# A change to a kernel

A Trainium2 kernel in raw Bass. Each change is traced through the code before it is run; then its result is given, and at the end why.

## The inputs

From the reference program:

~~~python
kernel_name = 'mk_audio_tower_d1_tok_audfeat512_r4_ddf76b'
~~~

The reference program's inputs, by name, type and shape:

~~~text
x: float32 [128, 750, 64]
L0_tok_w_off: float32 [32, 64, 16]
L0_tok_b_off: float32 [32]
L0_tok_w_def: float32 [128, 64, 16]
L0_tok_b_def: float32 [128]
L0_tok_cls_token: float32 [1, 1, 128]
L0_attn_Wq: float32 [128, 128]
L0_attn_Wk: float32 [128, 128]
L0_attn_Wv: float32 [128, 128]
L0_attn_W1: float32 [16, 256]
L0_attn_b1: float32 [16]
L0_attn_W2: float32 [1, 16]
L0_attn_b2: float32 [1]
L0_ffn_gate_w: float32 [8, 128]
L0_ffn_w1: float32 [8, 128, 128]
L0_ffn_b1: float32 [8, 128]
L0_ffn_w2: float32 [8, 128, 128]
L0_ffn_b2: float32 [8, 128]
L0_ffn_sw1: float32 [128, 128]
L0_ffn_sb1: float32 [128]
L0_ffn_sw2: float32 [128, 128]
L0_ffn_sb2: float32 [128]
~~~

## The kernel

This version passes the check below. Parts that the changes do not touch are left out, as marked.

~~~python
import concourse.bass as bass
from concourse import mybir
from contextlib import ExitStack
B, L, C = 128, 750, 64
K = 16
W = L // K
D = 128
S = W + 1
NB = 8
GB = 6
UNITS = B // NB
FULLER = (0, 4, 8, 12)
LP = 768
WP = LP // K
NG = 4
BP = NB // 2
GP = GB // 2
WG = WP // 16
NBLK = BP * WG
GBLK = GP * WG
XCOLS = 32 * NBLK
GCOLS = 32 * GBLK
TOK = GCOLS + 2 * W
COLS = NB * S
KP = K // 2
CH = LP // 128
HW = W * NG
RCOLS = 32 * WG
H = 16
E = 8
RT = 94
RN = COLS // RT
OBLK = -(-COLS // 32)
OLAST = COLS - 32 * (OBLK - 1)
QG = 6
QH = 4 * QG
EPS = 1e-5
ROUND = 8388608.0
TINY = 2.0 ** -126
CONSTS = [
# ... lines 41 to 48 left out
NFIRST = 7
AHEAD = {"m": 0, "e": 0, "r": -1, "f": -2, "g": -2, "d": -2, "c": 1, "b": 1, "n": 1, "h": 2, "k": 1, "a": 3, "p": 3,
         "q": 3, "y": 3, "t": 4, "x": 4}
SHIFTED = {
# ... lines 53 to 57 left out
ORDER = {
# ... lines 59 to 66 left out
ORDERS = {}
def wait(eng, sem, n):
    if isinstance(n, int) and n <= 0:
        return
    eng.wait_ge(sem, n)
class Chain:
    def __init__(self, eng, sem):
        self.eng, self.sem, self.n = eng, sem, 0
    def __call__(self, ins):
        ins.then_inc(self.sem, 1)
        self.n += 1
        self.eng.wait_ge(self.sem, self.n)
def audio_tower(nc, x, consts, rows, pw, pwx, est, out):
    fp32, bf16, i32 = mybir.dt.float32, mybir.dt.bfloat16, mybir.dt.int32
    ALU, ACT, AX = mybir.AluOpType, mybir.ActivationFunctionType, mybir.AxisListType
    ctx = ExitStack()
    with ctx:
        def sb(name, shape, dt=fp32):
            return ctx.enter_context(nc.sbuf_tensor(name, shape, dt))
        def sem(name):
            return ctx.enter_context(nc.semaphore(name))
        TH = sb("TH", [128, S, S])
        THf = TH[:, :, :].rearrange("p k q -> p (k q)")
        staged = {"sel": THf[0:72, 0:E * 128], "b2rep": THf[0:72, E * 128:E * 128 + 128]}
        b2r = THf[0:72, E * 128 + 128:E * 128 + 256]
        cs = {name: staged[name] if name in staged else sb("c_" + name, shape) for name, shape in CONSTS}
        ident, center = cs["ident"], cs["center"]
        wof = cs["wof"][:, :].rearrange("p (k o) -> p k o", o=32)
        wdef = cs["wdef"][:, :].rearrange("p (k d) -> p k d", d=D)
        w1e = cs["w1e"][:, :].rearrange("p (e f) -> p e f", f=128)
        w2e = cs["w2e"][:, :].rearrange("p (e f) -> p e f", f=128)
        base = cs["base"][:, :].rearrange("p (t n) -> p t n", n=4)
        identb = sb("identb", [128, 128], bf16)
        selb = sb("selb", [72, E, 128], bf16)
        b2t = [sb(f"b2t{i}", [72, 128], bf16) for i in range(3)]
        b2s = sb("b2s", [72, 128], bf16)
        spread = sb("spread", [128, 128])
        mean1 = sb("mean1", [128, 1])
        tables = sb("tables", [128, 1])
        scoreB = sb("scoreB", [128, 128])
        w1pad = sb("w1pad", [128, 2, 2, 32])
        w2blk = sb("w2blk", [128, 32])
        pe_b = sb("pe_b", [128, S])
        cls_pe = sb("cls_pe", [128, 1])
        xt = sb("xt", [128, NBLK, 4 * C])
        XT = sb("XT", [128, KP, XCOLS])
        off4 = sb("off4", [128, XCOLS])
        rowx, roww = (off4[:, 2 * RCOLS * i:2 * RCOLS * i + 2 * RCOLS].rearrange("p (e c) -> p e c", c=RCOLS) for i in range(2))
        offT = sb("offT", [128, NBLK, 32])
        px = sb("px", [128, GBLK, 4])
# ... lines 117 to 122 left out
        G = [sb(f"G{p}", [128, GBLK * 4, 2 * C]) for p in range(2)]
        VAL = sb("VAL", [128, WG * 4, C])
        VT = sb("VT", [128, KP, GCOLS + 2 * W])
        PXB = [sb(f"PXB{p}", [128, NG * WP * 8]) for p in range(2)]
        WYB = [sb(f"WYB{p}", [128, WP * 8]) for p in range(2)]
        XN = [sb(f"XN{p}", [128, 2, CH * C]) for p in range(2)]
        HT = [sb(f"HT{p}", [128, CH // 2, NG, HW]) for p in range(2)]
        h0 = [sb(f"h0{p}", [128, NB, S]) for p in range(2)]
        SQHC = sb("SQHC", [128, 2 * COLS])
        SQ = [SQHC[:, 0:COLS], sb("SQ1", [128, COLS])[:, :]]
        HC = [SQHC[:, COLS:2 * COLS], sb("HC1", [128, COLS])[:, :]]
        EST = SQHC[:, 0:2 * QG * S].rearrange("p (a n) -> p a n", a=2)
        Z = sb("Z", [128, NB, 64])
        XNE = sb("XNE", [128, 2, CH * C])
        PXE = sb("PXE", [128, NG * WP * 8])
        WYE = sb("WYE", [128, WP * 8])
        Z2 = [sb(f"Z2{p}", [128, COLS]) for p in range(2)]
        var = sb("var", [RT, RN])
        nt_ = sb("nt_", [RT, RN])
        ry = sb("ry", [RT, RN])
        ishift = sb("ishift", [RT, RN], i32)
        diag = [sb(f"diag{i}", [RT, RN, RT]) for i in range(2)]
        Y = sb("Y", [128, NB, S])
        V = sb("V", [128, NB // 2, 128])
        hq = sb("hq", [128, S])
        SC = sb("SC", [S, NB, 64])
        smx = sb("smx", [S, NB])
        ssum = sb("ssum", [S, NB])
        sinv = sb("sinv", [S, NB])
        PT = sb("PT", [128, NB // 2, 2 * S])
        h1 = [sb(f"h1{p}", [128, COLS]) for p in range(2)]
        lg = sb("lg", [RT, RN, E])
        eg = sb("eg", [RT, RN, E])
        gmx = sb("gmx", [RT, RN])
# ... lines 157 to 167 left out
        HS = sb("HS", [128, 32 * OBLK])
        HE = [sb(f"HE{i}", [128, COLS]) for i in range(4)]
        GE = [sb(f"GE{i}", [128, COLS]) for i in range(4)]
        h2 = HS
        OUTS = [sb(f"OUTS{p}", [128, OBLK, 32]) for p in range(2)]
        bank = [ctx.enter_context(nc.psum_tensor(f"bank{i}", [128, 512], fp32)) for i in range(8)]
        bank3b = bank[3][:, :].bitcast(bf16)
        awp = bank[1][:, 384:384 + GBLK * 8].rearrange("p (k s) -> p k s", s=2)
        HCB, LNB = (6, 5), (7, 5)
        def cols(t):
            return bank[t][:, 0:COLS]
        const_in, zeroed, psum_zeroed, setup_psum, setup_mats, dve_consts = (
# ... lines 180 to 185 left out
        gathered = [[sem(f"gathered{p}{j}") for j in range(GP)] for p in range(2)]
        xn_in, px_in, wy_in, out_done = ([sem(f"{n}{p}") for p in range(2)] for n in ("xn_in", "px_in", "wy_in", "out_done"))
        pw_out = sem("pw_out")
        x_turned, off_full, off_ready, ot_full, ot_read, idx_ready, pw_ready, rest_ready, e_ready = (
            sem(n) for n in ("x_turned", "off_full", "off_ready", "ot_full", "ot_read", "idx_ready", "pw_ready", "rest_ready", "e_ready"))
        nw_abs, e_abs = sem("nw_abs"), sem("e_abs")
        rowx_ready, roww_abs = sem("rowx_ready"), sem("roww_abs")
        off_first, off_first_ready, ot_first, ot_first_read, idx_first = (
            sem(n) for n in ("off_first", "off_first_ready", "ot_first", "ot_first_read", "idx_first"))
        g_free, vt_ready, tok_full, h0_ready = (sem(n) for n in ("g_free", "vt_ready", "tok_full", "h0_ready"))
        abs_ready, hat_ready, dense_full, dense_read = (
            sem(n) for n in ("abs_ready", "hat_ready", "dense_full", "dense_read"))
        hc_full, sq_ready, hc_ready, var_full, diag_ready, rstd_full, z_ready = (
            [sem(f"{n}{i}") for i in range(2)] for n in ("hc_full", "sq_ready", "hc_ready", "var_full", "diag_ready", "rstd_full", "z_ready"))
        hqk_full, y_full, y_ready, v_full, v_ready, add_ready, th_ready = (
            sem(n) for n in ("hqk_full", "y_full", "y_ready", "v_full", "v_ready", "add_ready", "th_ready"))
        s_full, sc_ready, exp_ready, p_ready, pt_full, pt_ready, av_full, h1_ready = (
            sem(n) for n in ("s_full", "sc_ready", "exp_ready", "p_ready", "pt_full",
                             "pt_ready", "av_full", "h1_ready"))
        gl_full, lg_ready, gexp_ready, c_ready, ct_full, ct_ready = (
            sem(n) for n in ("gl_full", "lg_ready", "gexp_ready", "c_ready", "ct_full", "ct_ready"))
        up_full, he_ready, cb_full, ge_ready, down_done, yacc_full, h2_ready, outs_ready = (
            sem(n) for n in ("up_full", "he_ready", "cb_full", "ge_ready", "down_done", "yacc_full", "h2_ready",
                             "outs_ready"))
        passed = sem("passed")
        dve_chain, act_chain = sem("dve_chain"), sem("act_chain")
        def load_first(eng, parts):
            for bp in parts:
                src = x[bass.ds(2 * bp, 2), :].rearrange("b (t w g n) -> g w b t n", t=WG, w=16, g=NG)
                for g in range(NG):
                    eng.dma_start(xt[32 * g:32 * g + 32, WG * bp:WG * bp + WG, :], src[g]).then_inc(x_in[bp], 16)
        def fuller_before(u):
            return sum(f < u for f in FULLER)
        def dense_before(u):
            return 2 * u + 2 * fuller_before(u)
        def later(u):
            return WG if u == 0 else 0
        def steps(engine, pieces, first, last):
            for s in range(first, last):
                for name in ORDERS.get(s, ORDER)[engine]:
                    u = s + SHIFTED[engine].get(name, AHEAD[name[0]])
                    if name in pieces and 0 <= u < UNITS:
                        pieces[name](u // 2, u % 2)
        block = ctx.enter_context(nc.Block())
        @block.sync
        def _(sp):
            def load_x(m, h):
                u = 2 * m + h
                for bp in range(BP):
                    if not (isinstance(m, int) and u == 0):
                        sp.wait_ge(x_turned, 4 * (u - 1) + bp + 1)
                    src = x[bass.ds(NB * u + 2 * bp, 2), :].rearrange(
                        "b (t w g n) -> g w b t n", t=WG, w=16, g=NG)
                    for g in range(NG):
                        sp.dma_start(xt[32 * g:32 * g + 32, WG * bp:WG * bp + WG, :], src[g]).then_inc(x_in[bp], 16)
            def next_x(m, h):
                if not (isinstance(m, int) and 2 * m + h < 1):
                    load_x(m, h)
# ... lines 244 to 258 left out
            def spread_positions(m, h):
                u = 2 * m + h
                sp.wait_ge(pw_out, 8 * 16 * (u + 1))
                sp.dma_start(PXB[h][:, :], pw[bass.ds(u, 1), 1].broadcast_to([128, NG * WP * 8])).then_inc(px_in[h], 16)
                wy = pw[bass.ds(u, 1), 0].rearrange("a (g n) -> g a n", g=NG)
                for g in range(NG):
                    sp.dma_start(WYB[h][32 * g:32 * g + 32, :], wy[g].broadcast_to([32, WP * 8])).then_inc(wy_in[h], 16)
                if u in FULLER:
                    v = fuller_before(u)
                    sp.wait_ge(pwx_out, 8 * 16 * (v + 1))
                    if v:
                        sp.wait_ge(dense_read, dense_before(FULLER[v - 1] + 1))
                    sp.dma_start(PXE[:, :], pwx[v:v + 1, 1].broadcast_to([128, NG * WP * 8])).then_inc(pxx_in, 16)
                    wy = pwx[v:v + 1, 0].rearrange("a (g n) -> g a n", g=NG)
                    for g in range(NG):
                        sp.dma_start(WYE[32 * g:32 * g + 32, :], wy[g].broadcast_to([32, WP * 8])).then_inc(wyx_in, 16)
            def load_rows(m, h):
                u = 2 * m + h
                if not (isinstance(m, int) and m == 0):
                    sp.wait_ge(dense_read, dense_before(u - 1))
                sp.dma_start(XN[h][:, :, :], x[bass.ds(NB * u + GB, 2), :].rearrange(
                    "b (p n) -> p b n", p=128)).then_inc(xn_in[h], 16)
                if u in FULLER:
                    v = fuller_before(u)
                    if v:
                        sp.wait_ge(dense_read, dense_before(FULLER[v - 1] + 1))
                    sp.dma_start(XNE[:, :, :], x[NB * u + GB - 2:NB * u + GB, :].rearrange(
                        "b (p n) -> p b n", p=128)).then_inc(xnx_in, 16)
            def write_estimate(a):
                def piece(m, h):
                    u = 2 * m + h
                    sp.wait_ge(est_ready, 2 * u + a + 1)
                    dst = est[bass.ds(u, 1), a].rearrange("u g p k -> p (u g) k")
                    sp.dma_start(dst, EST[0:128:4, a, :].rearrange("p (g k) -> p g k", k=S)).then_inc(est_out, 16)
                return piece
            def read_estimate(m, h):
                u = 2 * m + h
                src = est[bass.ds(u, 1)].rearrange("u a g (j b) k -> (u a g j) (b k)", j=4)
                sp.wait_ge(est_out, 2 * 16 * (u + 1))
                sp.dma_start(SC[:, :, 0:S], src[0:S, 0:COLS].rearrange("q (b k) -> q b k", k=S)).then_inc(est_in, 16)
            def store(m, h):
                u = 2 * m + h
                sp.wait_ge(outs_ready, u + 1)
                dst = out[bass.ds(COLS * u, 32 * (OBLK - 1)), :].rearrange("(k i) (g j) -> g i k j", i=32, g=4)
                end = out[bass.ds(COLS * u + 32 * (OBLK - 1), OLAST), :].rearrange("i (g j) -> g i j", g=4)
                for g in range(4):
                    sp.dma_start(dst[g], OUTS[h][32 * g:32 * g + 32, 0:OBLK - 1, :]).then_inc(out_done[h], 16)
                    sp.dma_start(end[g], OUTS[h][32 * g:32 * g + OLAST, OBLK - 1, :]).then_inc(out_done[h], 16)
# ... lines 307 to 314 left out
        @block.gpsimd
        def _(pool):
            for name, _s in CONSTS[1:NFIRST]:
                pool.dma_start(cs[name][:, :], consts[name]).then_inc(first_in, 16)
            pool.dma_start(ident[:, :], consts["ident"]).then_inc(ident_in, 16)
            pool.memset(w2blk[:, :], 0.0).then_inc(zeroed, 1)
            pool.memset(w1pad[:, :, :, :], 0.0).then_inc(zeroed, 1)
            pool.memset(PT[:, :, :], 0.0).then_inc(zeroed, 1)
            pool.memset(Z[:, :, :], 0.0).then_inc(zeroed, 1)
            pool.memset(SC[:, :, :], 0.0).then_inc(zeroed, 1)
            pool.memset(HS[:, :], 0.0).then_inc(zeroed, 1)
            pool.memset(VT[:, :, GCOLS - 4:GCOLS], 0.0).then_inc(zeroed, 1)
            pool.memset(spread[:, :], 0.375).then_inc(zeroed, 1)
            pool.memset(mean1[:, :], 1.0 / D).then_inc(zeroed, 1)
            def gathers(m, h):
                u = 2 * m + h
                for bp in range(GP - 1 if u in FULLER else GP):
                    if u == 0 and bp == 0:
                        pool.wait_ge(idx_first, 1)
                    else:
                        pool.wait_ge(idx_ready, u + 1)
                    if not (isinstance(m, int) and m == 0):
                        pool.wait_ge(g_free, GP * u - 5 + bp)
                    pool.sem_inc(passed, 1)
                    for k in range(4 * WG):
                        col = 4 * WG * bp + k
                        pool.indirect_dma_start(
                            out=G[h][:, col, :], out_offset=None, in_=x.rearrange("b (l c) -> (b l) c", c=C),
                            in_offset=bass.IndirectOffsetOnAxis(ap=idx[h][:, col:col + 1], axis=0),
                        ).then_inc(gathered[h][bp], 16)
# ... lines 345 to 347 left out
        def _(act):
            chain = Chain(act, act_chain)
            load_first(act, (1, 3))
            def offsets_out(m, h):
                u = 2 * m + h
                wait(act, ot_full, u)
                act.wait_ge(off_full, u + 1)
                wait(act, pw_out, 8 * 16 * u)
                wait(act, pwx_out, 8 * 16 * fuller_before(u))
                c = 32 * later(u)
                act.activation(off4[:, c:XCOLS], bank[0][:, c:XCOLS], ACT.Identity, bias=cs["boff"][:, 0:1]).then_inc(off_ready, 1)
            def first_offsets_out():
                act.wait_ge(off_first, 1)
                act.activation(off4[:, 0:32 * WG], bank[5][:, 0:32 * WG], ACT.Identity,
                               bias=cs["boff"][:, 0:1]).then_inc(off_first_ready, 1)
            def row_hats(m, h):
# ... lines 364 to 376 left out
                for i in range(2):
                    act.activation(e01[h][:, :, :, i], rest[:, :, :], ACT.Abs, bias=float(i)).then_inc(e_abs, 1)
                act.wait_ge(e_abs, 2 * u + 2)
                e = e01[h][:, :, :, :].rearrange("p t n s -> p (t n s)")
                act.activation(e, e, ACT.Relu, bias=1.0, scale=-1.0).then_inc(e_ready, 1)
            def hats(b, half):
# ... lines 383 to 397 left out
                def values(m, h):
                    u = 2 * m + h
                    if b >= 2 and u not in FULLER:
                        return
                    act.wait_ge(abs_ready, 3 * (2 * (dense_before(u) + b) + half + 1))
                    rows_ = HT[half][:, :, :, :].rearrange("p c g n -> p (c g n)")
                    act.activation(rows_, rows_, ACT.Relu, bias=1.0, scale=-1.0).then_inc(hat_ready, 1)
                return distances, values
            def squares(ln):
                def piece(m, h):
                    act.wait_ge(hc_full[ln], 2 * m + h + 1)
                    act.activation(SQ[ln], cols(HCB[ln]), ACT.Square).then_inc(sq_ready[ln], 1)
                    act.activation(HC[ln], cols(HCB[ln]), ACT.Copy).then_inc(hc_ready[ln], 1)
                return piece
            def value_rows(m, h):
                u = 2 * m + h
                act.wait_ge(v_full, u + 1)
                wait(act, av_full, u)
                act.activation(V[:, :, :], bank[7][:, :].rearrange("p (b n) -> p b n", n=128), ACT.Copy).then_inc(v_ready, 1)
            def hidden_tanh(u, half):
                act.wait_ge(add_ready, 2 * u + half + 1)
                q0, q1 = (0, QH) if half == 0 else (QH, S)
                act.activation(TH[:, q0:q1, :], TH[:, q0:q1, :], ACT.Tanh).then_inc(th_ready, 1)
            def m3(m, h):
                u = 2 * m + h
                act.wait_ge(y_full, u + 1)
                act.activation(Y[:, :, :].rearrange("p b s -> p (b s)"), cols(7), ACT.Copy).then_inc(y_ready, 1)
            def m4(m, h):
                u = 2 * m + h
                hidden_tanh(u, 0)
            def m5(m, h):
                hidden_tanh(2 * m + h, 1)
            def estimates(a):
                def piece(m, h):
                    act.wait_ge(est_full, 2 * (2 * m + h) + a + 1)
                    act.activation(EST[:, a, :], bank[7][:, 0:QG * S], ACT.Copy).then_inc(est_ready, 1)
                return piece
            def m6(m, h):
                act.wait_ge(sc_ready, 2 * m + h + 1)
                for b in range(NB):
                    ins = act.activation(SC[:, b, 0:S], SC[:, b, 0:S], ACT.Exp, bias=smx[:, b:b + 1],
                                         accum_out=ssum[:, b:b + 1])
                ins.then_inc(exp_ready, 1)
            def m7(m, h):
                act.wait_ge(pt_full, 2 * m + h + 1)
                for i in range(2):
                    ins = act.activation(PT[64 * i:64 * i + 64, :, S * i:S * i + S],
                                         bank[5][64 * i:64 * i + 64, 0:NB // 2 * S].rearrange("p (b s) -> p b s", s=S), ACT.Copy)
                ins.then_inc(pt_ready, 1)
            def m12(m, h):
                act.wait_ge(lg_ready, 2 * m + h + 1)
                act.activation(eg[:, :, :], lg[:, :, :], ACT.Exp).then_inc(gexp_ready, 1)
            def gc(m, h):
                u = 2 * m + h
                act.wait_ge(ct_full, u + 1)
                act.activation(cT[:, :], bank3b[0:72, 0:COLS], ACT.Copy).then_inc(ct_ready, 1)
            def shared_hidden(m, h):
                u = 2 * m + h
                act.wait_ge(up_full, 9 * u + 1)
                wait(act, outs_ready, u)
                act.activation(HS[:, 0:COLS], cols(2), ACT.Relu, bias=cs["fb1"][:, E:E + 1]).then_inc(he_ready, 1)
            def hidden(e):
                def piece(m, h):
                    u = 2 * m + h
                    act.wait_ge(up_full, 9 * u + e + 2)
                    wait(act, ge_ready, 8 * u + e - 3)
                    act.activation(HE[e % 4][:, :], cols(2), ACT.Relu, bias=cs["fb1"][:, e:e + 1]).then_inc(he_ready, 1)
                return piece
            act.wait_ge(zeroed, 9)
            act.activation(tables[:, :], mean1[:, :], ACT.Copy)
            act.wait_ge(psum_zeroed, 1)
            act.wait_ge(lneg_in, 16)
            pieces = {"m0": squares(0), "m3": m3, "m41": value_rows, "m4": m4, "m5": m5, "m51": estimates(0), "m52": estimates(1),
                      "r6": m6, "r7": m7, "r9": squares(1), "r12": m12,
                      "gc": gc, "fs": shared_hidden, "a3": offsets_out, "a4": row_hats}
            pieces.update({f"{'hkkk'[b]}{4 * max(b - 1, 0) + 2 * half + i}": hats(b, half)[i]
                           for b in range(4) for half in range(2) for i in range(2)})
            pieces.update({f"f{e}": hidden(e) for e in range(E)})
            first_offsets_out()
            steps("scalar", pieces, -3, -2)
            for name, _s in CONSTS[NFIRST + 1:]:
                act.dma_start(cs[name][:, :], consts[name]).then_inc(const_in, 16)
            act.wait_ge(zeroed, 1)
            for b in range(NB):
                act.dma_start(w2blk[H * b:H * b + H, 4 * b:4 * b + 1], rows["w2col"]).then_inc(blk_in, 16)
            steps("scalar", pieces, -2, 0)
            act.wait_ge(psum_zeroed, 8)
            act.wait_ge(setup_psum, 3)
            act.activation(scoreB[:, :], bank[2][:, 0:128], ACT.Copy, scale=float(D) ** -0.5).then_inc(setup_mats, 1)
            act.wait_ge(zeroed, 9)
            for qk in range(2):
                for par in range(2):
                    act.activation(w1pad[:, qk, par, H * par:H * par + H], bank[3 + qk][:, 0:H], ACT.Copy).then_inc(setup_mats, 1)
            steps("scalar", pieces, 0, UNITS + 2)
        @block.vector
        def _(dve):
# ... lines 494 to 499 left out
            def turn_x(bp):
                def piece(m, h):
                    u = 2 * m + h
                    dve.wait_ge(x_in[bp], 16 * NG * (u + 1))
                    if bp == 0:
                        wait(dve, off_full, u)
                    dve.transpose(XT[:, :, 96 * bp:96 * bp + 96].rearrange("p q (t i) -> p t q i", i=32),
                                  xt[:, WG * bp:WG * bp + WG, :].rearrange("p t (q i) -> p t q i", i=32)).then_inc(x_turned, 1)
                return piece
            def stage_a(m, h):
# ... lines 510 to 518 left out
                dve.tensor_tensor(rowx[:, first:2, :],
                                  bank[0][:, XCOLS - RCOLS * (2 - first):XCOLS].rearrange("p (e c) -> p e c", c=RCOLS),
                                  cs["rowadd"][:, :].unsqueeze(1).broadcast_to([128, 2 - first, RCOLS]),
                                  ALU.add).then_inc(rowx_ready, 1)
                places(u, a, GBLK, idx_ready, rest_ready)
                dve.wait_ge(idx_ready, u + 1)
                chain(dve.tensor_scalar(rowb[:, :], rowb[:, :], float(NB * LP), None, ALU.add))
            def places(u, a, z, placed, rested):
# ... lines 527 to 531 left out
                dve.tensor_tensor(idx[h][:, 4 * a:4 * z].rearrange("p (t n) -> p t n", n=4), rrg,
                                  rowb[:, a:z].unsqueeze(2).broadcast_to([128, z - a, 4]), ALU.add).then_inc(placed, 1)
                wait(dve, e_abs, 2 * u)
                ins = dve.scalar_tensor_tensor(rest[:, a:z, :], rrg, ROUND, pxg, ALU.subtract, ALU.subtract)
                if rested:
                    ins.then_inc(rested, 1)
                else:
                    chain(ins)
            def first_places():
                dve.wait_ge(ot_first, 1)
                dve.transpose(offT[:, 0:WG, :].rearrange("p t r -> p (t r)"), bank[5][:, 0:32 * WG]).then_inc(ot_first_read, 1)
                dve.wait_ge(ot_first_read, 1)
                places(0, 0, WG, idx_first, None)
            def rstd(ln):
                def piece(m, h):
                    dve.wait_ge(var_full[ln], 2 * m + h + 1)
                    chain(dve.tensor_scalar(var[:, :], bank[LNB[ln]][0:RT, COLS:COLS + RN], EPS, None, ALU.add))
                    chain(dve.tensor_scalar(ishift[:, :], var[:, :].bitcast(i32), 1, None, ALU.logical_shift_right))
                    chain(dve.tensor_scalar(ry[:, :].bitcast(i32), ishift[:, :], -1.0, float(0x5F1FFFF9), ALU.mult, ALU.add))
                    chain(dve.scalar_tensor_tensor(nt_[:, :], ry[:, :], -0.703952253, ry[:, :], ALU.mult, ALU.mult))
                    chain(dve.tensor_tensor(nt_[:, :], nt_[:, :], var[:, :], ALU.mult))
                    chain(dve.scalar_tensor_tensor(ry[:, :], nt_[:, :], 1.68191391, ry[:, :], ALU.add, ALU.mult))
                    chain(dve.tensor_tensor(nt_[:, :], ry[:, :], ry[:, :], ALU.mult))
                    chain(dve.tensor_tensor(nt_[:, :], nt_[:, :], var[:, :], ALU.mult))
                    chain(dve.scalar_tensor_tensor(nt_[:, :], nt_[:, :], -10.0 / 3.0, nt_[:, :], ALU.add, ALU.mult))
                    chain(dve.scalar_tensor_tensor(ry[:, :], nt_[:, :], 5.0, ry[:, :], ALU.add, ALU.mult))
                    dve.tensor_tensor(diag[ln][:, :, :], ident[0:RT, 0:RT].unsqueeze(1).broadcast_to([RT, RN, RT]),
                                      ry[:, :].unsqueeze(2).broadcast_to([RT, RN, RT]), ALU.mult).then_inc(diag_ready[ln], 1)
                return piece
            def normalize(ln):
                def piece(m, h):
                    dve.wait_ge(rstd_full[ln], 2 * m + h + 1)
                    dve.wait_ge(hc_ready[ln], 2 * m + h + 1)
                    if ln:
                        dve.tensor_tensor(Z2[h][:, :], HC[1], cols(5), ALU.mult).then_inc(z_ready[1], 1)
                    else:
                        dve.tensor_tensor(Z[:, :, 0:S], HC[0].rearrange("p (b s) -> p b s", b=NB),
                                          cols(7).rearrange("p (b s) -> p b s", b=NB), ALU.mult).then_inc(z_ready[0], 1)
                return piece
            def combine(bp):
                def piece(m, h):
                    u = 2 * m + h
                    if bp == GP - 1 and u in FULLER:
                        return
                    if bp == 0:
                        dve.wait_ge(e_ready, u + 1)
                        chain(dve.tensor_tensor(awp.rearrange("p (t n) s -> p t n s", n=4), e01[h][:, :, :, :],
                                                nw[h][:, :, :].unsqueeze(3).broadcast_to([128, GBLK, 4, 2]), ALU.mult))
                    skipped = sum(f <= u and f % 2 == h for f in FULLER) if bp == GP - 1 else 0
                    dve.wait_ge(gathered[h][bp], 16 * 4 * WG * (m + 1 - skipped))
                    k0 = 4 * WG * bp
                    n = 4 * WG
                    pairs = G[h][:, k0:k0 + n, :].rearrange("p k (s c) -> p k s c", s=2)
                    chain(dve.tensor_tensor(pairs, pairs, awp[:, k0:k0 + n, :].unsqueeze(3).broadcast_to([128, n, 2, C]), ALU.mult))
                    dve.tensor_tensor(VAL[:, :, :], pairs[:, :, 0, :], pairs[:, :, 1, :], ALU.add).then_inc(g_free, 1)
                    dve.wait_ge(g_free, GP * u + bp + 1)
                    if bp == 0:
                        wait(dve, tok_full, u)
                    dve.transpose(VT[:, :, 96 * bp:96 * bp + 96].rearrange("p q (t i) -> p t q i", i=32),
                                  VAL[:, :, :].rearrange("p (t n) (c i) -> p t (n c) i", t=WG, i=32)).then_inc(vt_ready, 1)
                return piece
            def dense_out(b):
                def piece(m, h):
                    u = 2 * m + h
                    if b >= 2 and u not in FULLER:
                        return
                    dve.wait_ge(dense_full, 2 * (dense_before(u) + b + 1))
                    got = bank[0][:, 0:2 * HW].rearrange("p (c n w) -> p c n w", c=2, n=4)
                    if b < 2:
                        dve.wait_ge(wy_in[h], 16 * NG * (m + 1))
                        dst = VT[:, :, GCOLS + W * b:GCOLS + W * b + W].rearrange("p (n c) w -> p c n w", c=2)
                        src = WYB[h][:, :]
                    else:
                        dve.wait_ge(wyx_in, 16 * NG * (fuller_before(u) + 1))
                        dst = VT[:, :, GCOLS - 96:GCOLS].rearrange("p (n c) (w i) -> p c n i w", c=2, i=2)[:, :, :, b - 2, 0:W]
                        src = WYE[:, :]
                    wait(dve, tok_full, u)
                    wy = src.rearrange("p (n w i) -> p i n w", n=4, i=2)[:, b % 2, :, 0:W]
                    for c in range(2):
                        ins = dve.tensor_tensor(dst[:, c], got[:, c], wy, ALU.mult)
                    ins.then_inc(dense_read, 1)
                    if b == 3:
                        dve.wait_ge(dense_read, dense_before(u + 1))
                        dve.sem_inc(g_free, 1)
                        dve.sem_inc(vt_ready, 1)
                return piece
            def b3(m, h):
                dve.wait_ge(tok_full, 2 * m + h + 1)
                got = bank[0][:, 0:GCOLS].rearrange("p (a w i) -> p a i w", a=GP, i=2)
                dst = h0[h][:, 0:GB, 1:S].rearrange("p (a i) w -> p a i w", i=2)
                for a in range(GP):
                    dve.tensor_tensor(dst[:, a], got[:, a, :, 0:W], pe_b[:, 1:S].unsqueeze(1).broadcast_to([128, 2, W]), ALU.add)
                dve.tensor_tensor(h0[h][:, GB:NB, 1:S], bank[0][:, GCOLS:TOK].rearrange("p (b w) -> p b w", b=2),
                                  pe_b[:, 1:S].unsqueeze(1).broadcast_to([128, 2, W]), ALU.add).then_inc(h0_ready, 1)
            def m3(m, h):
                dve.wait_ge(hqk_full, 2 * m + h + 1)
                chain(dve.tensor_scalar(hq[:, :], bank[6][:, 0:S], cs["b1h"][:, 0:1], None, ALU.add))
                pair_sums(0)
            def pair_sums(half):
                q0, q1 = (0, QH) if half == 0 else (QH, S)
                dve.tensor_tensor(TH[:, q0:q1, :], hq[:, q0:q1].unsqueeze(2).broadcast_to([128, q1 - q0, S]),
                                  bank[6][:, S:2 * S].unsqueeze(1).broadcast_to([128, q1 - q0, S]), ALU.add).then_inc(add_ready, 1)
            def m4(m, h):
                pair_sums(1)
            def m6(m, h):
                dve.wait_ge(s_full, 2 * m + h + 1)
                sc = bank[6][0:S, 0:COLS].rearrange("p (b s) -> p b s", b=NB)
                dve.wait_ge(est_in, 16 * (2 * m + h + 1))
                chain(dve.scalar_tensor_tensor(SC[:, :, 0:S], sc, cs["b2col"][0:S, 0:1], SC[:, :, 0:S], ALU.add, ALU.add))
                dve.tensor_reduce(smx[:, :], SC[:, :, 0:S], AX.X, ALU.max, negate=True).then_inc(sc_ready, 1)
            def m7(m, h):
                dve.wait_ge(exp_ready, 2 * m + h + 1)
                chain(dve.reciprocal(sinv[:, :], ssum[:, :]))
                dve.tensor_tensor(SC[:, :, 0:S], SC[:, :, 0:S], sinv[:, :].unsqueeze(2).broadcast_to([S, NB, S]),
                                  ALU.mult).then_inc(p_ready, 1)
            def m8(m, h):
                dve.wait_ge(av_full, 2 * m + h + 1)
                dve.tensor_tensor(h1[h][:, :], cols(5), h0[h][:, :, :].rearrange("p b s -> p (b s)"), ALU.add).then_inc(h1_ready, 1)
            def m12(m, h):
                u = 2 * m + h
                dve.wait_ge(gl_full, u + 1)
                glv = bank[5][0:RT, 0:RN * E].rearrange("p (t e) -> p t e", e=E)
                chain(dve.reduce_max(gmx[:, :], glv, AX.X))
                dve.tensor_tensor(lg[:, :, :], glv, gmx[:, :].unsqueeze(2).broadcast_to([RT, RN, E]),
                                  ALU.subtract).then_inc(lg_ready, 1)
            def m13(m, h):
                other = lg[:, :, :].unsqueeze(2).broadcast_to([RT, RN, E, E])
                own = lg[:, :, :].unsqueeze(3).broadcast_to([RT, RN, E, E])
                dve.wait_ge(lg_ready, 2 * m + h + 1)
                chain(dve.tensor_tensor(gt[:, :, :, :], other, own, ALU.subtract))
                gtv = gt[:, :, :, :].rearrange("p t i j -> p t (i j)")
                chain(dve.tensor_tensor(gtv, gtv, least[:, :].unsqueeze(1).broadcast_to([RT, RN, E * E]), ALU.is_ge))
                chain(dve.reduce_sum(rank[:, :, :], gt[:, :, :, :], AX.X))
# ... lines 665 to 673 left out
                def thrice(t):
                    return t[:, :, :].unsqueeze(2).broadcast_to([RT, RN, 3, E])
# ... lines 676 to 679 left out
            def weighted(e):
                def piece(m, h):
                    u = 2 * m + h
                    dve.wait_ge(he_ready, 9 * u + e + 2)
                    dve.wait_ge(cb_full, 8 * u + e + 1)
                    wait(dve, down_done, 9 * u + e - (2 if e >= 4 else 3))
                    dve.tensor_tensor(GE[e % 4][:, :], HE[e % 4][:, :], cols(3), ALU.mult).then_inc(ge_ready, 1)
                return piece
            def d8(m, h):
                dve.wait_ge(yacc_full, 2 * m + h + 1)
                dve.scalar_tensor_tensor(h2[:, 0:COLS], cols(4), cs["sb2"][:, 0:1], h1[h][:, :], ALU.add, ALU.add).then_inc(h2_ready, 1)
            def d9(m, h):
                u = 2 * m + h
                dve.wait_ge(h2_ready, u + 1)
                if not (isinstance(m, int) and m == 0):
                    dve.wait_ge(out_done[h], 8 * 16 * m)
                dve.transpose(OUTS[h][:, :, :].rearrange("p k j -> p (k j)"), h2[:, :]).then_inc(outs_ready, 1)
# ... lines 697 to 732 left out
        def _(pe):
            def b3(m, h):
                u = 2 * m + h
                if u == 0:
                    pe.wait_ge(const_in, 16 * (len(CONSTS) - NFIRST - 1))
                pe.wait_ge(vt_ready, GP * (u + 1))
                pe.wait_ge(dense_read, dense_before(u + 1))
                for q in range(KP):
                    mm = pe.matmul(bank[0][:, 0:TOK], wdef[:, q, :], VT[:, q, :], start=(q == 0), stop=(q == KP - 1))
                mm.then_inc(tok_full, 1)
            def a3(m, h):
                u = 2 * m + h
                if isinstance(m, int) and u < 2:
                    wait(pe, rowx_ready, u)
                else:
                    pe.wait_ge(h0_ready, u - 1)
                pe.wait_ge(x_turned, 4 * (u + 1))
                offsets(bank[0], 32 * later(u), XCOLS).then_inc(off_full, 1)
            def offsets(psum, c, z):
                for r in range(2):
                    for g in range(4):
                        q = 4 * r + g
                        mm = pe.matmul(psum[32 * g:32 * g + 32, c:z], wof[:, q, :], XT[:, q, c:z],
                                       start=(r == 0), stop=(r == 1), skip_group_check=True)
                return mm
            def a4(m, h):
                u = 2 * m + h
                c = 32 * later(u)
                pe.wait_ge(off_ready, u + 1)
                pe.matmul(bank[0][:, c:XCOLS], cs["selm"][:, :], off4[:, c:XCOLS], start=True, stop=True).then_inc(ot_full, 1)
            def first_places():
                pe.wait_ge(x_turned, 1)
                offsets(bank[5], 0, 32 * WG).then_inc(off_first, 1)
                pe.wait_ge(off_first_ready, 1)
                pe.matmul(bank[5][:, 0:32 * WG], cs["selm"][:, :], off4[:, 0:32 * WG], start=True, stop=True).then_inc(ot_first, 1)
            def dense(b, half):
                def piece(m, h):
                    u = 2 * m + h
                    if b >= 2 and u not in FULLER:
                        return
                    rows_, bb = (XN[h], b) if b < 2 else (XNE, b - 2)
                    if half == 0:
                        if b:
                            pe.wait_ge(dense_read, dense_before(u) + b)
                        elif u >= UNITS - 1:
                            pe.wait_ge(h0_ready, u)
                        else:
                            pe.wait_ge(rowx_ready, u + 2)
                        if b < 2:
                            pe.wait_ge(xn_in[h], 16 * (m + 1))
                        else:
                            pe.wait_ge(xnx_in, 16 * (fuller_before(u) + 1))
                    pe.wait_ge(hat_ready, 2 * (dense_before(u) + b) + half + 1)
                    for c in range(2):
                        for k in range(CH // 2):
                            ch = CH // 2 * half + k
                            for g in range(NG):
                                mm = pe.matmul(bank[0][32 * g:32 * g + 32, HW * c:HW * c + HW],
                                               rows_[:, bb, C * ch + 32 * c:C * ch + 32 * c + 32], HT[half][:, k, g, :],
                                               start=(c == 0 and ch == 0), stop=(ch == CH - 1), skip_group_check=True)
                    mm.then_inc(dense_full, 1)
                return piece
            def centered(ln):
                def piece(m, h):
                    u = 2 * m + h
                    if ln:
                        pe.wait_ge(h1_ready, u + 1)
                        src = h1[h][:, :]
                    else:
                        wait(pe, sc_ready, u)
                        pe.wait_ge(h0_ready, u + 1)
                        src = h0[h][:, :, :].rearrange("p b s -> p (b s)")
                    pe.matmul(cols(HCB[ln]), center[:, :], src, start=True, stop=True).then_inc(hc_full[ln], 1)
                return piece
            def variance(ln):
                def piece(m, h):
                    u = 2 * m + h
                    if ln:
                        pe.wait_ge(hc_ready[1], u + 1)
                    else:
                        wait(pe, est_ready, 2 * u)
                    pe.wait_ge(sq_ready[ln], u + 1)
                    for t in range(RN):
                        mm = pe.matmul(bank[LNB[ln]][0:RT, COLS + t:COLS + t + 1], SQ[ln][:, RT * t:RT * t + RT], mean1[:, :],
                                       start=True, stop=True)
                    mm.then_inc(var_full[ln], 1)
                return piece
            def spread_rstd(ln):
                def piece(m, h):
                    pe.wait_ge(diag_ready[ln], 2 * m + h + 1)
                    pe.matmul(cols(LNB[ln]), spread[0:RT, :], diag[ln][:, :, :].rearrange("p t r -> p (t r)"),
                              start=True, stop=True).then_inc(rstd_full[ln], 1)
                return piece
            def values(m, h):
                pe.wait_ge(y_ready, 2 * m + h + 1)
                for b in range(NB // 2):
                    mm = pe.matmul(bank[7][:, 128 * b:128 * b + 128], Z[:, 2 * b:2 * b + 2, :].rearrange("p b s -> p (b s)"),
                                   cs["wvT"][:, :], start=True, stop=True)
                mm.then_inc(v_full, 1)
            def m3(m, h):
                u = 2 * m + h
                pe.wait_ge(z_ready[0], u + 1)
                for qk in range(2):
                    for par in range(2):
                        for g in range(4):
                            mm = pe.matmul(bank[6][32 * g:32 * g + 32, qk * S:qk * S + S], w1pad[:, qk, par, :],
                                           Z[:, 2 * g + par, 0:S], start=(par == 0), stop=(par == 1), skip_group_check=True)
                mm.then_inc(hqk_full, 1)
                pe.matmul(cols(7), scoreB[:, :], Z[:, :, 0:S], start=True, stop=True).then_inc(y_full, 1)
            def m5(m, h):
                u = 2 * m + h
                pe.wait_ge(add_ready, 2 * u + 2)
                for b in range(NB):
                    mm = pe.matmul(bank[6][0:S, S * b:S * b + S], Y[:, b, :], Z[:, b, 0:S], start=True, stop=True)
                mm.then_inc(s_full, 1)
            def estimate(a):
                def piece(m, h):
                    u = 2 * m + h
                    pe.wait_ge(th_ready, 2 * u + a + 1)
                    if a == 0:
                        pe.wait_ge(v_ready, u + 1)
                    else:
                        pe.wait_ge(est_ready, 2 * u + 1)
                    for j in range(4):
                        q0, q1 = QH * a + j, min(QH * a + QH, S)
                        n = len(range(q0, q1, 4))
                        mm = pe.matmul(bank[7][32 * j:32 * j + 32, 0:n * S], w2blk[:, :], TH[:, q0:q1:4, :],
                                       start=True, stop=True, skip_group_check=True)
                    mm.then_inc(est_full, 1)
                return piece
            def m7(m, h):
                pe.wait_ge(p_ready, 2 * m + h + 1)
                wait(pe, lg_ready, 2 * m + h)
                pe.sem_inc(passed, 1)
                for b in range(NB // 2):
                    mm = pe.transpose(bank[5][:, S * b:S * b + S], SC[:, 2 * b:2 * b + 2, :].rearrange("p b s -> p (b s)"),
                                      ident[0:S, 0:S])
                mm.then_inc(pt_full, 1)
            def m8(m, h):
                pe.wait_ge(pt_ready, 2 * m + h + 1)
                for b in range(NB // 2):
                    mm = pe.matmul(bank[5][:, 2 * S * b:2 * S * b + 2 * S], V[:, b, :], PT[:, b, :], start=True, stop=True)
                mm.then_inc(av_full, 1)
            def m12(m, h):
                u = 2 * m + h
                pe.wait_ge(z_ready[1], u + 1)
                for t in range(RN):
                    mm = pe.matmul(bank[5][0:RT, E * t:E * t + E], Z2[h][:, RT * t:RT * t + RT], cs["gwT"][:, :],
                                   start=True, stop=True)
                mm.then_inc(gl_full, 1)
            def gc(m, h):
                u = 2 * m + h
                pe.wait_ge(c_ready, u + 1)
                wait(pe, ge_ready, 8 * u)
                for t in range(RN):
                    mm = pe.transpose(bank3b[0:72, RT * t:RT * t + RT], c3[:, t, :, :, :].rearrange("p a b e -> p (a b e)"),
                                      identb[0:RT, 0:RT])
                mm.then_inc(ct_full, 1)
            def up(e):
                def piece(m, h):
                    u = 2 * m + h
                    if e == E:
                        wait(pe, he_ready, 9 * u)
                    else:
                        pe.wait_ge(he_ready, 9 * u + e + 1)
                    pe.matmul(cols(2), w1e[:, e, :], Z2[h][:, :], start=True, stop=True).then_inc(up_full, 1)
                return piece
            def spread_weights(e):
                def piece(m, h):
                    u = 2 * m + h
                    if e == 0:
                        pe.wait_ge(ct_ready, u + 1)
                    else:
                        pe.wait_ge(ge_ready, 8 * u + e)
                    pe.matmul(cols(3), selb[:, e, :], cT[:, :], start=True, stop=True).then_inc(cb_full, 1)
                return piece
            def down(e):
                def piece(m, h):
                    u = 2 * m + h
                    if e == E:
                        pe.wait_ge(he_ready, 9 * u + 1)
                        wait(pe, h2_ready, u)
                    else:
                        pe.wait_ge(ge_ready, 8 * u + e + 1)
                    pe.matmul(cols(4), w2e[:, e, :], HS[:, 0:COLS] if e == E else GE[e % 4][:, :],
                              start=(e == E), stop=False).then_inc(down_done, 1)
                return piece
            def d8(m, h):
                pe.matmul(cols(4), b2s[:, :], cT[:, :], start=False, stop=True).then_inc(yacc_full, 1)
# ... lines 922 to 945 left out
def kernel(**inputs):
# ... lines 947 to 952 left out
    def taps(w):
        o = w.shape[0]
        return w.reshape(o, 2, 32, NG, 4).transpose(3, 2, 4, 1, 0).reshape(128, KP * o)
# ... lines 956 to 981 left out
    host = {
        "ident": np.eye(128, dtype=f), "wof": taps(a["L0_tok_w_off"][dydx]), "selm": selm.reshape(128, 128),
# ... lines 984 to 987 left out
        "w1qT": W1[:, :D].T, "w1kT": W1[:, D:].T, "b1h": np.tile(a["L0_attn_b1"], NB)[:, None],
# ... lines 989 to 992 left out
        "b2col": np.broadcast_to(a["L0_attn_b2"], (128, 1)), "b2rep": np.tile(a["L0_ffn_b2"], (9, 1)),
        "b2mask": np.repeat(np.tile(np.eye(3, dtype=f), (3, 1)), E, 0), "sb2": a["L0_ffn_sb2"][:, None],
# ... lines 995 to 998 left out
    for name, v in host.items():
        v = np.ascontiguousarray(v)
        arrays[f"in_{name}"] = v
        aps[name] = nc.dram_tensor(f"in_{name}", v.shape, mybir.dt.from_np(v.dtype), kind="ExternalInput").ap()
    out = nc.dram_tensor("out_0", (B * S, D), mybir.dt.float32, kind="ExternalOutput").ap()
    pw = nc.dram_tensor("pw", (UNITS, 2, NG * WP * 8), mybir.dt.float32, kind="Internal").ap()
    est = nc.dram_tensor("est", (UNITS, 2, QG, 32, S), mybir.dt.float32, kind="Internal").ap()
    pwx = nc.dram_tensor("pwx", (len(FULLER), 2, NG * WP * 8), mybir.dt.float32, kind="Internal").ap()
# ... lines 1007 to 1010 left out
~~~

## The check

Each version is built for the chip and then run in the instruction-level simulator with its race detector on. The run must end, and the outputs must be finite and agree with the reference within bounds. A version can fail by a data race, a semaphore race, a deadlock, NaN or inf, wrong values, a read of memory that it has not written, or a refusal by the build. The simulator fills memory that was never written with NaN and refuses most reads of bytes that still belong to an earlier tile. The race detector takes semaphore waits and drains, with what follows from them, as order. Queue order serves between TensorE's matmuls and transposes, except in the row-tile case below; on another engine it does not order a compute instruction's write after an earlier compute instruction's read, whatever the distance. It also counts as data races, when nothing orders them, two engines on one PSUM bank and 32-partition quadrant, reads included; two matmuls from different row tiles of one tiling mode into one bank and quadrant; and two Pool instructions in which different Q7 cores both read or both write the same 16 partitions, the cores being counted from each operand's start partition. A wait on an engine's compute instruction covers its earlier compute instructions. Most reads of SBUF or PSUM bytes last written under another tensor's name are refused, padding included.

## Change 1, to the kernel above

~~~diff
--- before.py
+++ after.py
@@ -100,8 +100,8 @@
         selb = sb("selb", [72, E, 128], bf16)
         b2t = [sb(f"b2t{i}", [72, 128], bf16) for i in range(3)]
         b2s = sb("b2s", [72, 128], bf16)
-        spread = sb("spread", [128, 128])
-        mean1 = sb("mean1", [128, 1])
+        spread = sb("spread", [128, RN, 128])
+        mean1 = sb("mean1", [128, 32])
         tables = sb("tables", [128, 1])
         scoreB = sb("scoreB", [128, 128])
         w1pad = sb("w1pad", [128, 2, 2, 32])
@@ -137,11 +137,11 @@
         PXE = sb("PXE", [128, NG * WP * 8])
         WYE = sb("WYE", [128, WP * 8])
         Z2 = [sb(f"Z2{p}", [128, COLS]) for p in range(2)]
-        var = sb("var", [RT, RN])
-        nt_ = sb("nt_", [RT, RN])
-        ry = sb("ry", [RT, RN])
-        ishift = sb("ishift", [RT, RN], i32)
-        diag = [sb(f"diag{i}", [RT, RN, RT]) for i in range(2)]
+        var = sb("var", [128, RT])
+        nt_ = sb("nt_", [128, RT])
+        ry = sb("ry", [128, RT])
+        ishift = nt_[:, :].bitcast(i32)
+        rstdT = [sb(f"rstdT{i}", [128, RT]) for i in range(2)]
         Y = sb("Y", [128, NB, S])
         V = sb("V", [128, NB // 2, 128])
         hq = sb("hq", [128, S])
@@ -195,8 +195,8 @@
         g_free, vt_ready, tok_full, h0_ready = (sem(n) for n in ("g_free", "vt_ready", "tok_full", "h0_ready"))
         abs_ready, hat_ready, dense_full, dense_read = (
             sem(n) for n in ("abs_ready", "hat_ready", "dense_full", "dense_read"))
-        hc_full, sq_ready, hc_ready, var_full, diag_ready, rstd_full, z_ready = (
-            [sem(f"{n}{i}") for i in range(2)] for n in ("hc_full", "sq_ready", "hc_ready", "var_full", "diag_ready", "rstd_full", "z_ready"))
+        hc_full, sq_ready, hc_ready, var_full, rstd_ready, rstd_full, z_ready = (
+            [sem(f"{n}{i}") for i in range(2)] for n in ("hc_full", "sq_ready", "hc_ready", "var_full", "rstd_ready", "rstd_full", "z_ready"))
         hqk_full, y_full, y_ready, v_full, v_ready, add_ready, th_ready = (
             sem(n) for n in ("hqk_full", "y_full", "y_ready", "v_full", "v_ready", "add_ready", "th_ready"))
         s_full, sc_ready, exp_ready, p_ready, pt_full, pt_ready, av_full, h1_ready = (
@@ -208,6 +208,7 @@
             sem(n) for n in ("up_full", "he_ready", "cb_full", "ge_ready", "down_done", "yacc_full", "h2_ready",
                              "outs_ready"))
         passed = sem("passed")
+        spread_clear = sem("spread_clear")
         dve_chain, act_chain = sem("dve_chain"), sem("act_chain")
         def load_first(eng, parts):
             for bp in parts:
@@ -324,7 +325,12 @@
             pool.memset(SC[:, :, :], 0.0).then_inc(zeroed, 1)
             pool.memset(HS[:, :], 0.0).then_inc(zeroed, 1)
             pool.memset(VT[:, :, GCOLS - 4:GCOLS], 0.0).then_inc(zeroed, 1)
-            pool.memset(spread[:, :], 0.375).then_inc(zeroed, 1)
+            pool.memset(spread[:, :, :], 0.0).then_inc(spread_clear, 1)
+            for j in range(RN):
+                pool.wait_ge(spread_clear, j + 1)
+                pool.memset(spread[32 * j:32 * j + 32, j, :], 0.375 / 32).then_inc(spread_clear, 1)
+            pool.wait_ge(spread_clear, RN + 1)
+            pool.sem_inc(zeroed, 1)
             pool.memset(mean1[:, :], 1.0 / D).then_inc(zeroed, 1)
             def gathers(m, h):
                 u = 2 * m + h
@@ -464,7 +470,7 @@
                     act.activation(HE[e % 4][:, :], cols(2), ACT.Relu, bias=cs["fb1"][:, e:e + 1]).then_inc(he_ready, 1)
                 return piece
             act.wait_ge(zeroed, 9)
-            act.activation(tables[:, :], mean1[:, :], ACT.Copy)
+            act.activation(tables[:, :], mean1[:, 0:1], ACT.Copy)
             act.wait_ge(psum_zeroed, 1)
             act.wait_ge(lneg_in, 16)
             pieces = {"m0": squares(0), "m3": m3, "m41": value_rows, "m4": m4, "m5": m5, "m51": estimates(0), "m52": estimates(1),
@@ -545,18 +551,16 @@
             def rstd(ln):
                 def piece(m, h):
                     dve.wait_ge(var_full[ln], 2 * m + h + 1)
-                    chain(dve.tensor_scalar(var[:, :], bank[LNB[ln]][0:RT, COLS:COLS + RN], EPS, None, ALU.add))
-                    chain(dve.tensor_scalar(ishift[:, :], var[:, :].bitcast(i32), 1, None, ALU.logical_shift_right))
-                    chain(dve.tensor_scalar(ry[:, :].bitcast(i32), ishift[:, :], -1.0, float(0x5F1FFFF9), ALU.mult, ALU.add))
+                    chain(dve.tensor_scalar(var[:, :], bank[LNB[ln]][:, COLS:COLS + RT], EPS, None, ALU.add))
+                    chain(dve.tensor_scalar(ishift, var[:, :].bitcast(i32), 1, None, ALU.logical_shift_right))
+                    chain(dve.tensor_scalar(ry[:, :].bitcast(i32), ishift, -1.0, float(0x5F1FFFF9), ALU.mult, ALU.add))
                     chain(dve.scalar_tensor_tensor(nt_[:, :], ry[:, :], -0.703952253, ry[:, :], ALU.mult, ALU.mult))
                     chain(dve.tensor_tensor(nt_[:, :], nt_[:, :], var[:, :], ALU.mult))
                     chain(dve.scalar_tensor_tensor(ry[:, :], nt_[:, :], 1.68191391, ry[:, :], ALU.add, ALU.mult))
                     chain(dve.tensor_tensor(nt_[:, :], ry[:, :], ry[:, :], ALU.mult))
                     chain(dve.tensor_tensor(nt_[:, :], nt_[:, :], var[:, :], ALU.mult))
                     chain(dve.scalar_tensor_tensor(nt_[:, :], nt_[:, :], -10.0 / 3.0, nt_[:, :], ALU.add, ALU.mult))
-                    chain(dve.scalar_tensor_tensor(ry[:, :], nt_[:, :], 5.0, ry[:, :], ALU.add, ALU.mult))
-                    dve.tensor_tensor(diag[ln][:, :, :], ident[0:RT, 0:RT].unsqueeze(1).broadcast_to([RT, RN, RT]),
-                                      ry[:, :].unsqueeze(2).broadcast_to([RT, RN, RT]), ALU.mult).then_inc(diag_ready[ln], 1)
+                    dve.scalar_tensor_tensor(rstdT[ln][:, :], nt_[:, :], 5.0, ry[:, :], ALU.add, ALU.mult).then_inc(rstd_ready[ln], 1)
                 return piece
             def normalize(ln):
                 def piece(m, h):
@@ -812,16 +816,18 @@
                     else:
                         wait(pe, est_ready, 2 * u)
                     pe.wait_ge(sq_ready[ln], u + 1)
-                    for t in range(RN):
-                        mm = pe.matmul(bank[LNB[ln]][0:RT, COLS + t:COLS + t + 1], SQ[ln][:, RT * t:RT * t + RT], mean1[:, :],
-                                       start=True, stop=True)
+                    for j in range(RN):
+                        mm = pe.matmul(bank[LNB[ln]][32 * j:32 * j + 32, COLS:COLS + RT], mean1[:, :], SQ[ln][:, RT * j:RT * j + RT],
+                                       start=True, stop=True, skip_group_check=True)
                     mm.then_inc(var_full[ln], 1)
                 return piece
             def spread_rstd(ln):
                 def piece(m, h):
-                    pe.wait_ge(diag_ready[ln], 2 * m + h + 1)
-                    pe.matmul(cols(LNB[ln]), spread[0:RT, :], diag[ln][:, :, :].rearrange("p t r -> p (t r)"),
-                              start=True, stop=True).then_inc(rstd_full[ln], 1)
+                    pe.wait_ge(rstd_ready[ln], 2 * m + h + 1)
+                    for j in range(RN):
+                        mm = pe.matmul(bank[LNB[ln]][:, RT * j:RT * j + RT], spread[:, j, :], rstdT[ln][:, :],
+                                       start=True, stop=True, skip_group_check=True)
+                    mm.then_inc(rstd_full[ln], 1)
                 return piece
             def values(m, h):
                 pe.wait_ge(y_ready, 2 * m + h + 1)
~~~

### Trace

1. The hunks in order.
- `spread` becomes `[128, RN, 128]` and `mean1` becomes `[128, 32]`.
- `var`, `nt_` and `ry` become `[128, RT]`. `ishift` becomes an int32 view of `nt_`, and the two `diag` tensors give way to two `rstdT` of `[128, RT]`.
- `diag_ready` becomes `rstd_ready`, and a semaphore `spread_clear` is added.
- Pool zeroes `spread`, sets four diagonal blocks with waits, then raises `zeroed` by `sem_inc`.
- The table warm-up on ACT reads `mean1[:, 0:1]`.
- `rstd` reads `bank[LNB[ln]][:, COLS:COLS + RT]` and ends in `rstdT[ln]`.
- `variance` swaps its operands and writes 32 partitions per j. `spread_rstd` becomes four matmuls.

2. Sizes. W = 46, S = 47, COLS = 376, RT = 94, RN = 4. The variance region is columns 376 to 469, inside 512 and so inside one bank. The largest j slice of `SQ` is 282:376, within 376. Bounds hold.

3. Space per partition.
- `spread` adds 1536 bytes and `mean1` adds 124.
- The three work tensors add 360 each, 1080 in all, and the old `ishift` gives back 16.
- `diag` gives back 2 × 1504 = 3008, and `rstdT` takes 2 × 376 = 752.
- The net is 468 bytes of growth. Lines 117 to 122 and 157 to 167 are left out, so the total cannot be formed. The kernel is large, so a small doubt remains.

4. The `zeroed` count. Before, nine Pool memsets each gave 1. Now w2blk, w1pad, PT, Z, SC, HS and VT give 7, the `sem_inc` gives 8 and `mean1` gives 9. `act.wait_ge(zeroed, 9)` can still be met, and only with all of them. Can the sequencer's `sem_inc` overtake memsets still running? The Trainium skill on PSUM warns that sequencer instructions do not wait for earlier engine work. Here `pool.wait_ge(spread_clear, RN + 1)` stands in front of it. The clear gives 1 and j = 0, 1, 2, 3 give 2, 3, 4, 5, so 5 is reached only when the last memset is done, and that wait covers the earlier ones. Closed by that wait.

5. Q7 cores. The full memset has core k on partitions 16k. The block at 96:128 counts its cores from partition 96, so other cores rewrite those partitions. The GPSIMD page asks for a semaphore wait where a Pool instruction reads partitions that a different core wrote, and the check above also counts two Pool instructions in which different cores both write the same 16 partitions. `pool.wait_ge(spread_clear, j + 1)` gives j = 0 the wait for 1, j = 2 for 3 and j = 3 for 4, each being the full count of what was issued. `mean1`, from partition 0 again, follows the wait for 5. No pair is left open.

6. First readers of `spread` and `mean1`. PE reads them after `sq_ready[0]`. ACT raises that in `squares(0)`, after `act.wait_ge(zeroed, 9)`. The warm-up on ACT follows the same wait. All bytes, zeros included, are written by then under their own names.

7. The variance matmul. The stationary `mean1[:, :]` is 128 × 32 and the moving operand is `SQ[ln][:, RT * j:RT * j + RT]`. The output is 32 × 94 on partitions 32j to 32j+31, and every row holds the sum over 128 features times 1/128. For j = 0 this is columns 0 to 93, for j = 3 columns 282 to 375. Do the four writes collide in one bank? All use K = 128 from partition 0, so they differ in column tile, not row tile, and lie in different quadrants. The start flag clears only the written quadrant's bits, and nothing is accumulating in that bank. Legal.

8. Quadrant 3 of the variance bank is new. For ln = 0 the bank is 7. `wait(pe, est_ready, 2 * u)` puts unit u after both estimate copies of u-1. Those follow `pe.wait_ge(v_ready, u + 1)`, so the copy of V, which used columns to 511, has finished. Y, read by ACT, comes earlier, because `values` waits for `y_ready`. For ln = 1 the bank is 5, and `pe.wait_ge(hc_ready[1], u + 1)` follows both ACT reads of it. The earlier residual read by DVE is behind `h1_ready`. No printed user touches quadrant 3 alone, so the wider footprint adds no new partner. The printed tenants of bank 5 stay in columns 0 to 375.

9. DVE chain. `ishift` is written from `var`, then `ry` is computed from `ishift`, then `nt_` is overwritten. Is the shared storage hurt? Each instruction goes through `chain`, so the read of `ishift` is complete before `nt_` is written again. All operands start at partition 0 and only one input is in PSUM. The arithmetic and the 4-byte types are unchanged.

10. The last instruction now reads `nt_` and `ry` without a chain wait. Can the next `rstd` write `nt_` too early? Its first instruction writes `var`, whose last reader was chained. The wait that `chain` adds after it covers the earlier unchained read before `ishift` is written. That closes it.

11. Reuse of `rstdT[ln]`. Unit u+1 writes it after `normalize` of unit u has waited for `rstd_full[ln]`. That increment hangs on the j = 3 matmul, and MATMULs complete in program order per the Trainium skill on TensorE. All four reads are over. On the other side, `pe.wait_ge(rstd_ready[ln], 2 * m + h + 1)` guards the first read, and each ln is raised once per unit, so counts agree. The next variance write follows the DVE read in the same way, because PE has already waited for `rstd_ready`.

12. The spread values. For j the output n, c is the sum over p of `spread[p, j, n]` × `rstdT[p, c]`. Only p in 32j to 32j+31 is nonzero: 32 × 0.375/32 × r = 0.375 r, the old factor. The other 96 partitions contribute zero times a finite number, since every quadrant holds a variance plus EPS. The four outputs, columns 0:94, 94:188, 188:282 and 282:376, tile `cols` exactly. A later start flag clears bits but keeps data, so the earlier slices survive. The order (b, s) matches that of SQ.

13. Removed parts. `diag_ready` had its increment and its wait both replaced. `ident` keeps other users. `dve_chain` values count themselves, so one fewer per piece leaves no stale constant. No cycle is added: PE waits for DVE's result exactly where it waited for the diagonal.

14. Weighing. No fault was found. The riskiest new access is the four-quadrant variance write into bank 7, closed by `wait(pe, est_ready, 2 * u)`. Next is the series of Pool memsets on different cores, closed by the `spread_clear` waits. The remaining doubt is the 468 bytes of space and the left-out lines. The forecast is that the version passes.

Verdict before the run: it passes the check (chance of passing: 88 in 100).

### Result

The version passed the check. It also gave the right result on a Trainium2 chip.

## Why change 1 passed

A near version failed with a data race:

~~~text
PsumBankConflict: PSUM bank conflict (core 0): PE WRITE(bank7) and the earlier PE WRITE(bank7) both use PSUM bank 7, partitions 0-31, and nothing orders them: the earlier instruction is PE instruction #293 and engine PE is only synchronized with PE instructions through #268. PSUM collision: two Tensor Engine matmuls from different row tiles (stationary operands at SBUF partitions 0 and 32, tiling mode 32x128) write the same PSUM bank quadrant (partitions 0-127 and 0-127) without ordering. The PE array runs different row tiles of one tiling mode concurrently; on trn2 this is NRT error 1004 (PSUM_COLLISION) at 4 or more fp32 columns per matmul and silently wrong sums at 1-2 columns.
[cut]
~~~

From that version to this one (the hunks that bear on the fault; 2 others are left out):

~~~diff
--- before.py
+++ after.py
@@ -101,5 +101,5 @@
         b2t = [sb(f"b2t{i}", [72, 128], bf16) for i in range(3)]
         b2s = sb("b2s", [72, 128], bf16)
-        spread = sb("spread", [128, 128])
+        spread = sb("spread", [128, RN, 128])
         mean1 = sb("mean1", [128, 32])
         tables = sb("tables", [128, 1])
@@ -209,4 +209,5 @@
                              "outs_ready"))
         passed = sem("passed")
+        spread_clear = sem("spread_clear")
         dve_chain, act_chain = sem("dve_chain"), sem("act_chain")
         def load_first(eng, parts):
@@ -325,5 +326,10 @@
             pool.memset(HS[:, :], 0.0).then_inc(zeroed, 1)
             pool.memset(VT[:, :, GCOLS - 4:GCOLS], 0.0).then_inc(zeroed, 1)
-            pool.memset(spread[:, :], 0.375 / 32).then_inc(zeroed, 1)
+            pool.memset(spread[:, :, :], 0.0).then_inc(spread_clear, 1)
+            for j in range(RN):
+                pool.wait_ge(spread_clear, j + 1)
+                pool.memset(spread[32 * j:32 * j + 32, j, :], 0.375 / 32).then_inc(spread_clear, 1)
+            pool.wait_ge(spread_clear, RN + 1)
+            pool.sem_inc(zeroed, 1)
             pool.memset(mean1[:, :], 1.0 / D).then_inc(zeroed, 1)
             def gathers(m, h):
@@ -820,6 +826,5 @@
                     pe.wait_ge(rstd_ready[ln], 2 * m + h + 1)
                     for j in range(RN):
-                        mm = pe.matmul(bank[LNB[ln]][:, RT * j:RT * j + RT], spread[32 * j:32 * j + 32, :],
-                                       rstdT[ln][32 * j:32 * j + 32, :],
+                        mm = pe.matmul(bank[LNB[ln]][:, RT * j:RT * j + RT], spread[:, j, :], rstdT[ln][:, :],
                                        start=True, stop=True, skip_group_check=True)
                     mm.then_inc(rstd_full[ln], 1)
~~~

The easiest place to break is `spread_rstd`, where four matmuls write all 128 partitions of one bank with no wait between them. Here each takes `spread[:, j, :]` and `rstdT[ln][:, :]`, so every contraction starts at partition 0 and fills all 128 rows. There are no differing row tiles, and TensorE queue order serves.

The near version sliced both operands at `32 * j:32 * j + 32`. Its message names stationary operands at partitions 0 and 32, mode 32x128, both writing bank 7 over partitions 0-127. That fits j = 0 and j = 1 of `spread_rstd(0)`, since `LNB` is 7 there. The slices of columns are disjoint, but the rule goes by bank and quadrant. The rule stands in the message and in the Trainium skill on PSUM, which says that different row tiles may not access one bank at the same time.

The full-height contraction is right only because `spread` is zero outside partitions 32j to 32j+31 of block j. Pool writes those zeros first, and the `spread_clear` waits order the blocks after them. The factor stays 32 × 0.375/32 = 0.375. `variance` also writes one bank four times, but with K = 128 and outputs in four different quadrants, so it uses column tiles.

The trace in hindsight. Step 12 comes nearest: it shows that the zero blocks make the full-height matmuls right. No step asks whether the spread matmuls could be different row tiles. Step 7 asks it only of the variance writes, and step 14 ranks those riskiest, so the main risk was closed only in part.

Step 8 says "No printed user touches quadrant 3 alone". The j = 3 matmul of `estimate` writes only `bank[7][96:128, ...]`. The `est_ready` wait, which step 8 cites, orders it.

Steps 6 and 11 place pieces in a sequence partly set by the left-out `ORDER` and `SHIFTED`. The first `act.wait_ge(zeroed, 9)` closes step 6 whatever that sequence is. The pass settles the space doubt of step 3, whose 468 bytes recount correctly.

To carry over. When a change splits a matmul into several that write the same PSUM bank and quadrants, check the start partition and height of each stationary operand: unordered 32-row slices are different row tiles, while full-height operands padded with written zeros are not.
